# A change to a kernel

A Trainium2 kernel in raw Bass. Each change is traced through the code before it is run; then its result is given, and at the end why.

## The inputs

From the reference program:

~~~python
kernel_name = 'mk_xattn_seq_d4_seqx_r4_62b66b'
~~~

The reference program's inputs, by name, type and shape:

~~~text
x: float32 [4, 512, 256]
ctx_768: float32 [4, 64, 192]
L0_xattn_pre_w1: float32 [192, 256]
L0_xattn_pre_w2: float32 [256, 256]
L0_xattn_norm_w: float32 [4, 256]
L0_xattn_in_proj_w: float32 [4, 1024, 256]
L0_xattn_conv_w: float32 [4, 512, 4]
L0_xattn_conv_b: float32 [4, 512]
L0_xattn_x_proj_w: float32 [4, 48, 512]
L0_xattn_dt_proj_w: float32 [4, 512, 16]
L0_xattn_dt_proj_b: float32 [4, 512]
L0_xattn_A_log: float32 [4, 512, 16]
L0_xattn_D_param: float32 [4, 512]
L0_xattn_out_proj_w: float32 [4, 256, 512]
L0_xattn_final_norm_w: float32 [256]
L1_xattn_ln1_w: float32 [256]
L1_xattn_ln1_b: float32 [256]
L1_xattn_ln2_w: float32 [256]
L1_xattn_ln2_b: float32 [256]
L1_xattn_ln3_w: float32 [256]
L1_xattn_ln3_b: float32 [256]
L1_xattn_sa_qw: float32 [256, 256]
L1_xattn_sa_qb: float32 [256]
L1_xattn_sa_kw: float32 [256, 256]
L1_xattn_sa_kb: float32 [256]
L1_xattn_sa_vw: float32 [256, 256]
L1_xattn_sa_vb: float32 [256]
L1_xattn_sa_pw: float32 [256, 256]
L1_xattn_sa_pb: float32 [256]
L1_xattn_ca_qw: float32 [256, 256]
L1_xattn_ca_qb: float32 [256]
L1_xattn_ca_kw: float32 [256, 192]
L1_xattn_ca_kb: float32 [256]
L1_xattn_ca_vw: float32 [256, 192]
L1_xattn_ca_vb: float32 [256]
L1_xattn_ca_pw: float32 [256, 256]
L1_xattn_ca_pb: float32 [256]
L1_xattn_fc1_w: float32 [1024, 256]
L1_xattn_fc1_b: float32 [1024]
L1_xattn_fc2_w: float32 [256, 1024]
L1_xattn_fc2_b: float32 [256]
L2_xattn_wq1: float32 [256, 1024]
L2_xattn_wk1: float32 [256, 1024]
L2_xattn_wv1: float32 [256, 1024]
L2_xattn_wo1: float32 [1024, 256]
L2_xattn_g1: float32 [256]
L2_xattn_b1: float32 [256]
L2_xattn_wq2: float32 [256, 1024]
L2_xattn_wk2: float32 [192, 1024]
L2_xattn_wv2: float32 [192, 1024]
L2_xattn_wo2: float32 [1024, 256]
L2_xattn_g2: float32 [256]
L2_xattn_b2: float32 [256]
L2_xattn_w_ff: float32 [256, 2048]
L2_xattn_b_ff: float32 [2048]
L2_xattn_w_out: float32 [1024, 256]
L2_xattn_b_out: float32 [256]
L2_xattn_g3: float32 [256]
L2_xattn_b3: float32 [256]
L3_xattn_ln1_g: float32 [256]
L3_xattn_ln1_b: float32 [256]
L3_xattn_ln2_g: float32 [256]
L3_xattn_ln2_b: float32 [256]
L3_xattn_ln3_g: float32 [256]
L3_xattn_ln3_b: float32 [256]
L3_xattn_sa_wq: float32 [256, 1024]
L3_xattn_sa_wk: float32 [256, 1024]
L3_xattn_sa_wv: float32 [256, 1024]
L3_xattn_sa_wo: float32 [1024, 256]
L3_xattn_sa_bo: float32 [256]
L3_xattn_ca_wq: float32 [256, 1024]
L3_xattn_ca_wk: float32 [192, 1024]
L3_xattn_ca_wv: float32 [192, 1024]
L3_xattn_ca_wo: float32 [1024, 256]
L3_xattn_ca_bo: float32 [256]
L3_xattn_ff_w1: float32 [256, 2048]
L3_xattn_ff_b1: float32 [2048]
L3_xattn_ff_w2: float32 [1024, 256]
L3_xattn_ff_b2: float32 [256]
~~~

## The kernel

This version passes the check below. Parts that the changes do not touch are left out, as marked.

~~~python
import numpy as np
import concourse.bass as bass
from concourse import mybir
from contextlib import ExitStack
F32 = mybir.dt.float32
ALU = mybir.AluOpType
ACT = mybir.ActivationFunctionType
AX = mybir.AxisListType
P = 128
D = 256
KD = D // P
NB = 4
CTX = 192
EPS = 1e-5
START = 1
NPRE = 64
S0 = 512
T = NPRE + S0
# ... lines 19 to 22 left out
KI = DI // P
DS = 16
# ... lines 25 to 27 left out
EDGE = 2.0 ** -11
NBC = 2 * DS
# ... lines 30 to 36 left out
A_DTB = A_CB + KI
A_LOG = A_DTB + KI
A_COLS = A_LOG + KI * DS
B_OUT = 0
B_D = B_OUT + KI * D
B_COLS = B_D + KI
NXZ = 2 * KI
HK = KI // 2
HC = HK * T
NJ = 2 * DS
NDA = 4
NUH = 6
SLOT = [j % 6 for j in range(12)] + [j % 5 for j in range(NJ - 12)]
# ... lines 50 to 67 stand in the diff
    if isinstance(n, int):
        return prep * min(n + 1, NU) + end * max(n - 1, 0)
    return prep * (n + 1) + end * (n - 1)
def mamba_stack(nc, hT, IDENT, wa, wb, x_t, ctx_t, pre_w, ones, fin_norm):
    ctx = ExitStack()
    with ctx:
        def sb(name, shape, d=F32):
            return ctx.enter_context(nc.sbuf_tensor(name, shape, d))
        def sem(name):
            return ctx.enter_context(nc.semaphore(name))
        steps = []
        def step(name):
            steps.append(sem(name))
            return steps[-1]
        WA = sb("WA", [P, A_COLS])
# ... lines 83 to 85 left out
        EPSC = sb("EPSC", [P, 1])
        HN = sb("HN", [P, KD, T])
        RSTD = sb("RSTD", [P, T])
        XPAD = sb("XPAD", [P, KI, PAD + T])
        E = XPAD[:, :, 0:T]
        LG = sb("LG", [P, KI, T])
        XS = sb("XS", [P, 2 * KI * T])
        ZS = sb("ZS", [P, 2 * KI * T])
        DT = sb("DT", [P, 2 * KI * T])
        DTX = sb("DTX", [P, 2 * KI * T])
        NEGA = sb("NEGA", [P, 2 * KI * DS])
        ALOG = sb("ALOG", [P, KI * DS])
        BCF = sb("BCF", [NXP, T])
        BC = sb("BC", [P, NBB, 2, T])
        bc_rows = nc.dram_tensor("bc_rows", (2, NBC * T), F32, kind="Internal").ap()
# ... lines 101 to 107 left out
        s_wa = sem("s_wa")
# ... lines 109 to 112 left out
        s_full = step("s_full")
        s_free = step("s_free")
        s_sq = step("s_sq")
        s_rstd = step("s_rstd")
        s_hn = step("s_hn")
        s_xi = step("s_xi")
        s_z = step("s_z")
        s_conv = step("s_conv")
        s_xs = step("s_xs")
        s_bcf = step("s_bcf")
# ... lines 123 to 128 stand in the diff
        s_scan = step("s_scan")
        s_hc = step("s_hc")
        s_y = step("s_y")
        s_gate = step("s_gate")
        s_add = step("s_add")
        s_oc = step("s_oc")
        s_yv = step("s_yv")
        s_tail = step("s_tail")
        s_dv = step("s_dv")
        s_ac = step("s_ac")
# ... lines 139 to 151 left out
        with nc.Block() as block:
            @block.sync
            def _(sp):
                for s in steps:
                    sp.sem_inc(s, START)
        with nc.Block() as block:
            @block.sync
            def _(sp):
                sp.dma_start(ONES[:, :], ones).then_inc(s_const, 16)
                sp.dma_start(FIN[:, :], fin_norm).then_inc(s_const, 16)
                sp.dma_start(hT[:, :, :].rearrange("p k (b t) -> p k b t", t=T)[:, 0, :, NPRE:T],
                             x_t[:, 0, :, :]).then_inc(s_h, 16)
                sp.dma_start(hT[:, :, :].rearrange("p k (b t) -> p k b t", t=T)[:, 1, :, NPRE:T],
                             x_t[:, 1, :, :]).then_inc(s_h, 16)
                sp.dma_start(XS[:, 0:2 * NB * NPRE], ctx_t).then_inc(s_h, 16)
                sp.dma_start(ZS[:, 0:2 * 2 * D], pre_w).then_inc(s_h, 16)
                def layer(w, n):
                    return w[bass.ds(n // NB, 1), :, :].rearrange("o p c -> (o p) c")
# ... lines 170 to 175 stand in the diff
                        sp.wait_ge(s_tail, START + n)
                    sp.dma_start(WB[:, :], layer(wb, n)).then_inc(s_wb, 16)
                def load_state(n, s):
                    if s >= NBB or not isinstance(n, int) or n:
                        sp.wait_ge(s_hc, START + n * NJ + 2 * (s - NBB + 1))
                    row = bc_rows[bass.ds(n % 2, 1), 2 * s * T:(2 * s + 2) * T]
                    sp.dma_start(BC[:, s % NBB, :, :].rearrange("p a t -> p (a t)"),
                                 row.broadcast_to([P, 2 * T])).then_inc(s_bc[s % NBB], 16)
                def store_rows(n):
                    sp.wait_ge(s_bcf, START + n + 1)
                    sp.dma_start(bc_rows[bass.ds(n % 2, 1), :].rearrange("o (r t) -> (o r) t", t=T),
                                 BCF[0:NBC, :]).then_inc(s_rows, 16)
                    sp.wait_ge(s_rows, 16 * n + 16)
                def body(n, scan, prep, end):
                    if not scan:
                        if prep:
# ... lines 192 to 198 left out
                    for s in range(NBB, DS):
                        load_state(n, s)
                        if s == 12 and end:
                            load_b(n)
                    if prep:
# ... lines 204 to 208 left out
                windows(sp, body, NU - 2)
            @block.tensor
            def _(pe):
                pe.wait_ge(s_const, 32)
                pe.wait_ge(s_h, 64)
                ctx_in = XS[:, 0:2 * NB * NPRE].rearrange("p (k n) -> p k n", k=2)
# ... lines 215 to 222 left out
                mid = LG[:, 0:2, 0:256]
# ... lines 224 to 232 left out
                def body(n, scan, prep, end):
                    uses, base = window_uses(prep, end), before(n, N_PREP, N_END)
                    par = n % 2
                    nxt = n + 1
                    npar = nxt % 2
                    done = [0]
                    def use(kind, i):
                        assert uses[done[0]] == (kind, i)
                        if scan or end or done[0]:
# ... lines 242 to 249 left out
                    def prep_step(kind, i):
                        use(kind, i)
                        if kind == "ms":
                            pe.wait_ge(s_sq, START + nxt + 1)
                            for k in range(KD):
                                mm = halves(P, ONES[:, :], cut(HN[:, k, :]), k == 0, k == KD - 1)
                        if kind == "xz":
                            if i == 0:
                                pe.wait_ge(s_wa, 16 * nxt + 16)
                                pe.wait_ge(s_hn, START + nxt + 1)
                            for k in range(KD):
                                mm = halves(P, w_in[:, k, i * P:(i + 1) * P], cut(HN[:, k, :]), k == 0, k == KD - 1)
                        if kind == "xp":
                            pe.wait_ge(s_xs, START + nxt + 1)
                            for k in range(KI):
                                mm = halves(NXP, w_xp[:, k, :],
                                            lambda a, k=k: XS[:, bass.ds(npar * (KI * T) + k * T + a * HT, HT)],
                                            k == 0, k == KI - 1)
                        if kind == "dt":
                            if i == 0:
                                pe.wait_ge(s_bcf, START + nxt + 1)
                            mm = halves(P, w_dto[:, i * P:(i + 1) * P], cut(BCF[NBC:NXP, :]), True, True)
                        mm.then_inc(s_full, 1)
                    def add_up(s, h, first_of):
                        j = 2 * s + h
                        pe.wait_ge(s_hc, START + first_of * NJ + j + 1)
                        for a, b in YSEG:
                            mm = pe.matmul(Y[:, h * YHALF + a:h * YHALF + b], IDENT[:, :], UH[:, SLOT[j], a:b],
                                           start=(s == 0), stop=(s == DS - 1))
                        mm.then_inc(s_y, 1)
                    def project(m):
                        use("O", m)
                        if m == 0:
                            pe.wait_ge(s_yv, START + n)
                            pe.wait_ge(s_wb, 16 * n)
                        for k in range(KI):
                            mm = halves(P, w_out[:, k, m * P:(m + 1) * P], cut(LG[:, k, :]), k == 0, k == KI - 1)
                        mm.then_inc(s_full, 1)
                    for s in range(DS):
# ... lines 289 to 306 stand in the diff
                    pe.wait_ge(s_sq, START + NU + b + 1)
                    pe.wait_ge(s_free, START + ALL + b)
                    for k in range(KD):
                        for a in range(2):
                            mm = pe.matmul(PAIR[:, a, 0:256], ONES[:, :], HN[:, k, a * 256:(a + 1) * 256], start=(k == 0), stop=(k == KD - 1))
                    mm.then_inc(s_full, 1)
            @block.scalar
            def _(act):
                links = [0]
                act.preload_act_table_set("silu_and_others")
                for m in range(KD):
                    act.wait_ge(s_pmm, START + m + 1)
                    act.activation(LG[:, m, 0:256], Y[:, 512 * m:512 * m + 256], ACT.Silu).then_inc(s_pact, 1)
                hv = hT[:, :, :].rearrange("p k (b t) -> p k b t", t=T)
                act.wait_ge(s_pmm, START + 2 * KD)
                for m in range(KD):
                    act.activation(hv[:, m, :, 0:NPRE],
                                   Y[:, 1024 + 512 * m:1024 + 512 * m + 256].rearrange("p (b t) -> p b t", b=NB),
                                   ACT.Copy).then_inc(s_pact, 1)
                act.preload_act_table_set("natural_log_exp_and_others")
                def body(n, scan, prep, end):
                    uses, base = window_uses(prep, end), before(n, N_PREP, N_END)
                    par = n % 2
                    nxt = n + 1
# ... lines 331 to 337 stand in the diff
                        ins.then_inc(s_ac, 1)
                        if wait:
                            act.wait_ge(s_ac, START + nxt * k0 + step[0])
                    def full(kind, i):
                        act.wait_ge(s_full, START + base + uses.index((kind, i)) + 1)
                    def squares():
                        if end:
                            act.wait_ge(s_tail, START + n - 1)
                        if not scan:
                            act.wait_ge(s_pact, START + 2 * KD)
                            act.wait_ge(s_h, 64)
                        act.activation(HN[:, :, :], hT[:, :, bass.ds(hb, T)], ACT.Square).then_inc(s_sq, 1)
                    def prep_read(kind, i):
                        full(kind, i)
                        if kind == "ms":
                            own(act.activation(half(RSTD[:, :]), pair, ACT.Ln, bias=EPSC[:, 0:1]))
                            act.sem_inc(s_free, 1)
                            act.activation(RSTD[:, :], RSTD[:, :], ACT.Exp, scale=-0.5).then_inc(s_rstd, 1)
                        if kind == "xz" and i < KI:
                            act.activation(half(XPAD[:, i, PAD:PAD + T]), pair, ACT.Copy).then_inc(s_xi, 1)
                            act.wait_ge(s_xi, START + nxt * KI + i + 1)
                            act.sem_inc(s_free, 1)
                        if kind == "xz" and i >= KI:
                            if i == KI and end:
                                act.wait_ge(s_yv, START + n)
                            act.activation(half(ZS[:, bass.ds(off + (i - KI) * T, T)]), pair, ACT.Copy).then_inc(s_z, 1)
                            act.wait_ge(s_z, START + nxt * KI + i - KI + 1)
                            act.sem_inc(s_free, 1)
                        if kind == "xp":
                            if scan:
                                act.wait_ge(s_rows, 16 * nxt)
                            act.activation(half(BCF[:, :]), PAIR[0:NXP, :, 0:HT], ACT.Copy).then_inc(s_bcf, 1)
                            act.wait_ge(s_bcf, START + nxt + 1)
                            act.sem_inc(s_free, 1)
                        if kind == "dt":
                            if i == 0:
                                act.wait_ge(s_conv, START + nxt * KI + KI)
                            bias = WA[:, A_DTB + i:A_DTB + i + 1]
# ... lines 376 to 388 stand in the diff
                        own(act.activation(XS[:, bass.ds(off, KI * T)], XS[:, bass.ds(off, KI * T)], ACT.Silu), wait=False)
                        own(act.activation(ZS[:, bass.ds(off, KI * T)], ZS[:, bass.ds(off, KI * T)], ACT.Silu))
                        act.sem_inc(s_xs, 1)
                        act.preload_act_table_set("natural_log_exp_and_others")
                    def decay(s, h):
                        j = 2 * s + h
                        if j >= NDA or end:
                            act.wait_ge(s_scan, START + n * NJ + j - NDA + 1)
                        for c in range(HK):
                            cc = h * HK + c
                            ins = act.activation(DA[:, j % NDA, c * T + 1:(c + 1) * T],
# ... lines 400 to 408 stand in the diff
                            act.wait_ge(s_add, START + (n - 1) * KD + m)
                        elif prep:
                            act.wait_ge(s_hn, START + n + 2)
                        act.activation(half(RSTD[:, :]), pair, ACT.Copy).then_inc(s_oc, 1)
                        act.wait_ge(s_oc, START + (n - 1) * KD + m + 1)
# ... lines 414 to 435 stand in the diff
                for b in range(NB):
                    act.wait_ge(s_tail, START + NU)
                    if b:
                        act.wait_ge(s_fin, START + b)
                    act.activation(HN[:, :, 0:S0], hT[:, :, b * T + NPRE:(b + 1) * T], ACT.Square).then_inc(s_sq, 1)
                    act.wait_ge(s_full, START + ALL + b + 1)
                    act.activation(RSTD[:, 0:S0].rearrange("p (a n) -> p a n", a=2), PAIR[:, :, 0:256], ACT.Ln,
                                   bias=EPSC[:, 0:1]).then_inc(s_free, 1)
                    act.wait_ge(s_free, START + ALL + b + 1)
                    act.activation(RSTD[:, 0:S0], RSTD[:, 0:S0], ACT.Exp, scale=-0.5).then_inc(s_rstd, 1)
            @block.gpsimd
            def _(pool):
                pool.memset(EPSC[:, :], EPS).then_inc(s_zero, 1)
                pool.memset(DA[:, :, :], 0.0).then_inc(s_zero, 1)
                def body(n, scan, prep, end):
                    if not scan:
                        return
                    for j in range(NJ):
                        pool.wait_ge(s_scan, START + n * NJ + j + 1)
                        h = UH[:, SLOT[j], :].rearrange("p (c t) -> p c t", c=HK)
                        pool.tensor_tensor(h, h, BC[:, (j // 2) % NBB, 1, :].unsqueeze(1).broadcast_to([P, HK, T]),
                                           ALU.mult).then_inc(s_hc, 1)
                windows(pool, body)
            @block.vector
            def _(dve):
                def body(n, scan, prep, end):
                    par = n % 2
                    nxt = n + 1
                    npar = nxt % 2
                    off = npar * (KI * T)
                    eoff = off
                    hb = (nxt % NB) * T
# ... lines 468 to 470 left out
                    def own(ins):
                        step[0] += 1
                        ins.then_inc(s_dv, 1)
                        dve.wait_ge(s_dv, START + start + step[0])
                    def norm():
                        dve.wait_ge(s_rstd, START + nxt + 1)
                        dve.wait_ge(s_wa, 16 * nxt + 16)
                        for k in range(KD):
                            ins = dve.scalar_tensor_tensor(out=HN[:, k, :], in0=hT[:, k, bass.ds(hb, T)],
                                                           scalar=WA[:, A_NORM + k:A_NORM + k + 1],
                                                           in1=RSTD[:, :], op0=ALU.mult, op1=ALU.mult)
                        ins.then_inc(s_hn, 1)
                    def conv(c):
                        if c == 0:
                            own(dve.memset(XPAD[:, :, 0:PAD], 0.0))
                        dve.wait_ge(s_xi, START + nxt * KI + c + 1)
                        dst = XS[:, bass.ds(off + c * T, T)]
                        w = WA[:, A_CONV + c * DC:A_CONV + (c + 1) * DC]
                        own(dve.tensor_scalar(dst, XPAD[:, c, 0:T], w[:, 0:1], WA[:, A_CB + c:A_CB + c + 1], ALU.mult, ALU.add))
                        for j in range(1, DC):
                            ins = dve.scalar_tensor_tensor(out=dst, in0=XPAD[:, c, j:j + T], scalar=w[:, j:j + 1],
                                                           in1=dst, op0=ALU.mult, op1=ALU.add)
# ... lines 493 to 514 stand in the diff
                            dve.wait_ge(s_bc[s % NBB], 16 * (n * (DS // NBB) + s // NBB + 1))
                        if BEFORE[j] >= 0 or end:
                            dve.wait_ge(s_y, START + n * NJ + BEFORE[j] + 1)
                        u = UH[:, SLOT[j], :].rearrange("p (c t) -> p c t", c=HK)
                        x = DTX[:, bass.ds(par * (KI * T) + (j % 2) * HC, HC)].rearrange("p (c t) -> p c t", c=HK)
                        dve.tensor_tensor(u, x, BC[:, (j // 2) % NBB, 0, :].unsqueeze(1).broadcast_to([P, HK, T]),
                                          ALU.mult).then_inc(s_u, 1)
                    def recur(j):
                        dve.wait_ge(s_u, START + n * NJ + j + 1)
                        dve.wait_ge(s_da, START + n * NJ + j + 1)
                        dve.tensor_tensor_scan(UH[:, SLOT[j], :], DA[:, j % NDA, :], UH[:, SLOT[j], :], 0.0,
                                               ALU.mult, ALU.add).then_inc(s_scan, 1)
                    def gate():
                        dve.wait_ge(s_y, START + n * NJ)
                        dve.wait_ge(s_wb, 16 * n)
                        for c in range(KI):
                            y = (c // HK) * YHALF + (c % HK) * T
                            own(dve.scalar_tensor_tensor(out=LG[:, c, :], in0=XS[:, bass.ds(eoff + c * T, T)],
                                                         scalar=WB[:, B_D + c:B_D + c + 1], in1=Y[:, y:y + T],
                                                         op0=ALU.mult, op1=ALU.add))
                        dve.sem_inc(s_gate, 1)
                        dve.tensor_tensor(LG[:, :, :], LG[:, :, :],
                                          ZS[:, bass.ds(eoff, KI * T)].rearrange("p (c t) -> p c t", c=KI),
                                          ALU.mult).then_inc(s_yv, 1)
                    def add(m):
                        dve.wait_ge(s_oc, START + (n - 1) * KD + m + 1)
                        h = hT[:, m, bass.ds(((n - 1) % NB) * T, T)]
                        dve.tensor_tensor(h, h, RSTD[:, :], ALU.add).then_inc(s_add, 1)
                        dve.wait_ge(s_add, START + (n - 1) * KD + m + 1)
                        if m == KD - 1:
                            dve.sem_inc(s_tail, 1)
                    if scan:
                        dve.wait_ge(s_dt, START + n + 1)
# ... lines 548 to 558 stand in the diff
                            gate()
                        if end and s in (4, 6):
# ... lines 561 to 568 stand in the diff
                    dve.wait_ge(s_rstd, START + NU + b + 1)
                    for k in range(KD):
                        ins = dve.scalar_tensor_tensor(out=hT[:, k, b * T + NPRE:(b + 1) * T], in0=hT[:, k, b * T + NPRE:(b + 1) * T],
                                                       scalar=FIN[:, k:k + 1], in1=RSTD[:, 0:S0], op0=ALU.mult, op1=ALU.mult)
                    ins.then_inc(s_fin, 1)
CTX_C = CTX
NT = 3
NH = 16
HD = 64
HP = NH // 2
SC = 64
FF = 1024
KF = FF // P
# ... lines 582 to 586 left out
V_BK = V_BQ + 2 * HP
V_BV = V_BK + 2 * HP
V_BO = V_BV + 2 * HP
V_BF = V_BO + 2 * KD
# ... lines 591 to 596 left out
def transformer_layers(nc, hT, IDENT, vecs, whp, wo, wff, ctx_t, ones, out):
    ctx = ExitStack()
    with ctx:
# ... lines 600 to 604 left out
        def step(name):
            steps.append(sem(name))
            return steps[-1]
        ONES = sb("ONES2", [P, P])
        EPSC = sb("EPSC2", [P, 1])
        VEC = sb("VEC", [P, V_COLS])
# ... lines 611 to 683 left out
        s_ac = step("t_scalar_steps")
        s_out = sem("t_out_stored")
        XADD = 3 * NB * KD
        with nc.Block() as block:
            @block.sync
            def _(sp):
                for s in steps:
                    sp.sem_inc(s, START)
        with nc.Block() as block:
            @block.sync
            def _(sp):
                sp.dma_start(ONES[:, :], ones).then_inc(s_const, 16)
                sp.dma_start(CTX[:, :, :], ctx_t.rearrange("p (k n) -> p k n", k=KD)).then_inc(s_const, 16)
                def pair(l, cross, h2, sub, first):
                    if not first:
                        sp.wait_ge(s_whpu, START + l * 2 * HP + cross * HP + h2 * 2 + sub - 1)
                    sp.dma_start(WHP[:, sub, :],
                                 whp[bass.ds(l * 2 * HP + cross * HP + h2 * 2 + sub, 1), :, :].rearrange("o p c -> (o p) c")
                                 ).then_inc(s_whp[sub], 16)
                def layer(l, first):
                    if not first:
                        sp.wait_ge(s_x, START + l * XADD)
                    sp.dma_start(VEC[:, :], vecs[bass.ds(l, 1), :, :].rearrange("o p c -> (o p) c")).then_inc(s_vec, 16)
# ... lines 707 to 709 left out
                    sp.dma_start(WFF[:, :], wff[bass.ds(l, 1), :, :].rearrange("o p c -> (o p) c")).then_inc(s_wff, 16)
                    with sp.Fori(1 if first else 0, 2 * HP // 2) as h2:
# ... lines 712 to 714 left out
                with sp.Fori(1, NT) as l:
                    layer(l, False)
                sp.wait_ge(s_x, START + NT * XADD)
                sp.dma_start(out[:, 0, :, :], xv[:, 0, :, :]).then_inc(s_out, 16)
                sp.dma_start(out[:, 1, :, :], xv[:, 1, :, :]).then_inc(s_out, 16)
                sp.wait_ge(s_out, 32)
            @block.gpsimd
            def _(pool):
# ... lines 723 to 725 left out
                def load_wo(n):
                    pool.dma_start(WO[:, :], wo[bass.ds(n, 1), :, :].rearrange("o p c -> (o p) c")).then_inc(s_wo, 16)
# ... lines 728 to 735 left out
            def _(pe):
# ... lines 737 to 748 left out
                def self_body(l, h2, sub, b):
                    it = l * HP * NB + h2 * 2 * NB + sub * NB + b
                    w = wq[sub]
                    for j in range(3):
# ... lines 753 to 759 left out
                        for k in range(KD):
                            mm = pe.matmul(PS[:, 6 + j % 2, :], w[:, k, j * P:(j + 1) * P], HN[:, k, bass.ds(b * S0, S0)],
# ... lines 762 to 862 left out
                def project(l, cross):
                    pe.wait_ge(s_wo, 16 * (2 * l + cross + 1))
                    if cross:
                        pe.wait_ge(s_ca, START + (l + 1) * HP * NB)
                    else:
                        pe.wait_ge(s_at, START + (l + 1) * HP * NB)
                    for b in range(NB):
                        for m in range(KD):
                            for h in range(HP):
                                mm = pe.matmul(PS[:, 2 * b + m, :], wo_s[:, h, m * P:(m + 1) * P],
                                               ATT[:, (h * NB + b) * S0:(h * NB + b + 1) * S0], start=(h == 0), stop=(h == HP - 1))
                            mm.then_inc(s_op, 1)
                def feed_forward(l):
                    with pe.Fori(0, NB) as b:
                        it = l * NB + b
                        def first(f):
# ... lines 879 to 884 left out
                            for g in range(2):
                                for k in range(KD):
                                    mm = pe.matmul(PS[:, 2 * (f % 2) + g, :], w1[:, k, g * FF + f * P:g * FF + (f + 1) * P],
                                                   HN[:, k, bass.ds(b * S0, S0)], start=(k == 0), stop=(k == KD - 1))
# ... lines 889 to 905 left out
                with pe.Fori(0, NT) as l:
# ... lines 907 to 911 left out
                    project(l, 0)
                    norm_all(l, 1)
                    pairs(lambda h2, sub: cross_pair(l, h2, sub))
                    project(l, 1)
# ... lines 916 to 918 left out
            def _(act):
                act.wait_ge(s_zero, START + 3)
                def norm_all(l, w):
# ... lines 922 to 925 left out
                    for b in range(NB):
                        act.wait_ge(s_var, START + n + b + 1)
                        act.activation(LRS[:, b, :], PS[:, 4 + b, :], ACT.Ln, bias=EPSC[:, 0:1]).then_inc(s_ac, 1)
                        act.wait_ge(s_ac, START + n + b + 1)
                        act.activation(LRS[:, b, :], LRS[:, b, :], ACT.Exp, scale=-0.5).then_inc(s_rstd, 1)
                def self_body(l, h2, sub, b):
# ... lines 932 to 934 left out
                    act.activation(QK[:, 1, :], PS[:, 7, :], ACT.Identity, bias=VEC[:, bass.ds(V_BK + hp, 1)]).then_inc(s_kv, 1)
                    act.wait_ge(s_pj, START + 3 * it + 3)
                    act.activation(QK[:, 2, :], PS[:, 6, :], ACT.Identity, bias=VEC[:, bass.ds(V_BV + hp, 1)]).then_inc(s_kv, 1)
                    for i in range(NI):
                        if i == 1:
                            act.wait_ge(s_vt, START + it + 1)
                            act.activation(VN[:, :, :], PS[:, 7, :].rearrange("p (t m) -> p t m", t=QT), ACT.Copy).then_inc(s_vn, 1)
                        act.wait_ge(s_mx, START + it * NI + i + 1)
                        act.wait_ge(s_tp, START + (it * NI + i - 2 if i >= 3 else it * NI))
                        act.activation(PB[:, i % 3, :], PS[:, i % 3, :], ACT.Exp, bias=STAT[:, 0, i:i + 1],
                                       accum_out=STAT[:, 1, i:i + 1]).then_inc(s_p, 1)
                def cross_pair(l, h2, sub):
# ... lines 947 to 949 left out
                    for j in range(2):
                        r = slice(j * HD, (j + 1) * HD)
                        ins = act.activation(KB[r, :, r], PS[r, 7, 0:NB * SC].rearrange("p (b m) -> p b m", b=NB), ACT.Identity,
                                             bias=VEC[r, bass.ds(V_BK + HP + hp, 1)])
                    ins.then_inc(s_ck, 1)
                    for j in range(2):
                        r, c = slice(j * HD, (j + 1) * HD), slice(j * HD, (j + 1) * HD)
                        ins = act.activation(VB[r, :, c], PS[r, 6, :].rearrange("p (b m) -> p b m", b=NB)[:, :, c], ACT.Copy)
                    ins.then_inc(s_cv, 1)
                    def exps(b):
                        act.wait_ge(s_cx, START + it * NB + b + 1)
                        act.activation(PB[:, b % 2, :], PB[:, b % 2, :], ACT.Exp).then_inc(s_ce, 1)
                    def turned(b):
# ... lines 963 to 965 left out
                        act.activation(PT[:, b % 2, :], PS[:, 4 + b % 2, :], ACT.Copy).then_inc(s_ctr, 1)
                    def output(b):
                        act.wait_ge(s_co, START + it * NB + b + 1)
                        act.activation(ATT[:, bass.ds(hp * (NB * S0) + b * S0, S0)], PS[:, 6 + b % 2, :], ACT.Identity,
                                       bias=VEC[:, bass.ds(V_BV + HP + hp, 1)]).then_inc(s_ca, 1)
# ... lines 971 to 977 left out
                def feed_forward(l):
                    with act.Fori(0, NB) as b:
                        it = l * NB + b
                        for f in range(KF):
                            act.wait_ge(s_fa, START + it * KF + f + 1)
                            act.wait_ge(s_fm, START + (it * KF + f - 1 if f >= 2 else it * KF))
                            act.activation(GE[:, f % 2, :], PS[:, 2 * (f % 2) + 1, :], ACT.Gelu,
                                           bias=VEC[:, V_BF + KF + f:V_BF + KF + f + 1]).then_inc(s_fg, 1)
# ... lines 986 to 999 left out
            def _(dve):
# ... lines 1001 to 1003 left out
                def norm_all(l, w):
# ... lines 1005 to 1008 left out
                    for b in range(NB):
                        dve.wait_ge(s_mean, START + n + b + 1)
                        for k in range(KD):
                            ins = dve.tensor_tensor(HN[:, k, b * S0:(b + 1) * S0], xv[:, k, b, :], PS[:, b, :], ALU.subtract)
                        ins.then_inc(s_cent, 1)
                    step = 0
                    for b in range(NB):
                        dve.wait_ge(s_rstd, START + n + b + 1)
                        for k in range(KD):
                            v = HN[:, k, b * S0:(b + 1) * S0]
                            c = V_LNG + w * KD + k
                            dve.scalar_tensor_tensor(out=v, in0=v, scalar=VEC[:, c:c + 1], in1=LRS[:, b, :],
                                                     op0=ALU.mult, op1=ALU.mult).then_inc(s_dv, 1)
                            step += 1
                        for k in range(KD):
# ... lines 1024 to 1026 left out
                            ins = dve.tensor_scalar(v, v, VEC[:, c:c + 1], None, ALU.add)
                        ins.then_inc(s_hn, 1)
                    assert step == K_NORM
                def self_body(l, h2, sub, b):
# ... lines 1031 to 1034 left out
                    dve.tensor_scalar(QK[:, 0, :], PS[:, 6, :], VEC[:, bass.ds(V_BQ + hp, 1)], VEC[:, V_SCALE:V_SCALE + 1],
                                      ALU.add, ALU.mult).then_inc(s_q, 1)
# ... lines 1037 to 1050 left out
                    dve.tensor_tensor(OV[:, :, :].rearrange("p t (j d) -> p (t j) d", j=2),
                                      PS[:, 5, :].rearrange("p (i d) -> p i d", i=NI),
                                      STAT[:, 2, :].unsqueeze(2).broadcast_to([P, NI, HD]), ALU.mult).then_inc(s_ov, 1)
                    dve.wait_ge(s_ot, START + it + 1)
                    dve.tensor_copy(ATT[:, bass.ds(hp * (NB * S0) + b * S0, S0)], PS[:, 6, :]).then_inc(s_at, 1)
                def cross_pair(l, h2, sub):
# ... lines 1057 to 1060 left out
                    def own(ins):
                        step[0] += 1
                        ins.then_inc(s_dv, 1)
                        dve.wait_ge(s_dv, START + start + step[0])
                    def query(b):
# ... lines 1066 to 1068 left out
                        dve.tensor_scalar(QC[:, b % 2, :], PS[:, b % 2, :], VEC[:, bass.ds(V_BQ + HP + hp, 1)],
                                          VEC[:, V_SCALE:V_SCALE + 1], ALU.add, ALU.mult).then_inc(s_cqr, 1)
                    def items(ap):
                        return ap.rearrange("p (i d) -> p i d", i=NI)
                    def shift(b):
# ... lines 1074 to 1077 left out
                        own(dve.tensor_reduce(st, items(PS[:, 2 + b % 2, :]), AX.X, ALU.max))
                        dve.tensor_tensor(items(PB[:, b % 2, :]), items(PS[:, 2 + b % 2, :]),
                                          st.unsqueeze(2).broadcast_to([P, NI, HD]), ALU.subtract).then_inc(s_cx, 1)
                    def normalise(b):
                        dve.wait_ge(s_ce, START + it * NB + b + 1)
                        s, r = STAT[:, 3 * (b % 2) + 1, :], STAT[:, 3 * (b % 2) + 2, :]
                        own(dve.tensor_reduce(s, items(PB[:, b % 2, :]), AX.X, ALU.add))
                        own(dve.reciprocal(r, s))
                        own(dve.tensor_tensor(items(PB[:, b % 2, :]), items(PB[:, b % 2, :]),
                                              r.unsqueeze(2).broadcast_to([P, NI, HD]), ALU.mult))
                        dve.sem_inc(s_cp, 1)
# ... lines 1089 to 1096 left out
                def add(l, w):
                    for b in range(NB):
                        for m in range(KD):
                            dve.wait_ge(s_op, START + (2 * l + w) * NB * KD + b * KD + m + 1)
                            c = V_BO + w * KD + m
                            dve.scalar_tensor_tensor(out=xv[:, m, b, :], in0=PS[:, 2 * b + m, :], scalar=VEC[:, c:c + 1],
                                                     in1=xv[:, m, b, :], op0=ALU.add, op1=ALU.add).then_inc(s_x, 1)
                def feed_forward(l):
                    with dve.Fori(0, NB) as b:
                        it = l * NB + b
                        for f in range(KF):
# ... lines 1108 to 1111 left out
                            dve.scalar_tensor_tensor(out=GG[:, f % 2, :], in0=PS[:, 2 * (f % 2), :],
                                                     scalar=VEC[:, V_BF + f:V_BF + f + 1], in1=GE[:, f % 2, :],
                                                     op0=ALU.add, op1=ALU.mult).then_inc(s_fm, 1)
                        dve.wait_ge(s_fo, START + it + 1)
                        for m in range(KD):
                            xb = hT[:, m, bass.ds(b * T + NPRE, S0)]
                            dve.scalar_tensor_tensor(out=xb, in0=PS[:, 4 + m, :], scalar=VEC[:, V_BE + m:V_BE + m + 1],
                                                     in1=xb, op0=ALU.add, op1=ALU.add).then_inc(s_x, 1)
                with dve.Fori(0, NT) as l:
# ... lines 1121 to 1125 left out
                    add(l, 0)
# ... lines 1127 to 1130 left out
                    add(l, 1)
                    norm_all(l, 2)
                    feed_forward(l)
def build(nc, a, out):
    ctx = ExitStack()
    with ctx:
# ... lines 1137 to 1139 left out
        with nc.Block() as block:
            @block.sync
            def _(sp):
                sp.dma_start(IDENT[:, :], a["ident"]).then_inc(s_id, 16)
                sp.wait_ge(s_id, 16)
# ... lines 1145 to 1155 left out
def _mamba_arrays(w):
    wa, wb = [], []
    for l in range(NL):
        xp = w["x_proj_w"][l]
        bc = xp[DR:].reshape(2, DS, DI).transpose(1, 0, 2).reshape(NBC, DI)
        wa.append(np.concatenate([
            _chunks(w["in_proj_w"][l].T), _chunks(np.concatenate([bc, xp[:DR]]).T),
# ... lines 1163 to 1166 left out
def _layer_arrays(kw):
# ... lines 1168 to 1170 left out
    layers.append(dict(
# ... lines 1172 to 1177 left out
        scale=(D // NH) ** -0.5))
    h = lambda n: kw["L2_xattn_" + n]
    layers.append(dict(
# ... lines 1181 to 1183 left out
        scale=HD ** -0.5))
    f = lambda n: kw["L3_xattn_" + n]
    layers.append(dict(
# ... lines 1187 to 1189 left out
        w2=f("ff_w2"), b2=f("ff_b2"), scale=HD ** -0.5))
    vecs, whp, wo, wff = [], [], [], []
    for a in layers:
        cols = a["gains"] + a["shifts"] + [a["qkv_b"][c][x] for x in range(3) for c in range(2)] + a["o_b"] + [a["b1"], a["b2"]]
        vecs.append(np.concatenate([_chunks(c) for c in cols] + [np.full((P, 1), a["scale"], np.float32)], axis=1))
# ... lines 1195 to 1200 left out
def kernel(**inputs):
# ... lines 1202 to 1218 left out
    aps = {n: nc.dram_tensor(n, a.shape, mybir.dt.from_np(a.dtype), kind="ExternalInput").ap() for n, a in arrays.items()}
    out = nc.dram_tensor("y_t", (P, KD, NB, S0), F32, kind="ExternalOutput").ap()
# ... lines 1221 to 1224 left out
~~~

## The check

Each version is built for the chip and then run in the instruction-level simulator with its race detector on. The run must end, and the outputs must be finite and agree with the reference within bounds. A version can fail by a data race, a semaphore race, a deadlock, NaN or inf, wrong values, a read of memory that it has not written, or a refusal by the build. The simulator fills memory that was never written with NaN and refuses most reads of bytes that still belong to an earlier tile.

## Change 1, to the kernel above

~~~diff
--- before.py
+++ after.py
@@ -50,18 +50,15 @@
 BEFORE = [max(i for i in range(-NJ, j) if SLOT[i % NJ] == SLOT[j]) for j in range(NJ)]
 YSEG = [(0, 512), (512, 1024), (1024, HC)]
 YHALF = 1536
-PREP_SLOTS = ([(0, ("ms", 0))] + [(2 + m // 2, ("xz", m)) for m in range(NXZ)]
-              + [(10, ("xp", 0))] + [(10, ("dt", 0))] + [(11, ("dt", c)) for c in range(1, KI)])
+PREP_SLOTS = ([(0, ("ms", 0)), (2, ("xz", 0))] + [(1 + m, ("xz", m)) for m in range(1, NXZ)]
+              + [(10, ("xp", 0))] + [(11 + c // 2, ("dt", c)) for c in range(KI)])
 END_SLOTS = [(3, ("O", 0)), (5, ("O", 1))]
+SOFTPLUS = {(12, 1): (0, False), (13, 0): (0, True), (13, 1): (KD, False), (14, 0): (KD, True)}
 NBB = 4
 def window_uses(prep, end):
-    uses = []
-    for s in range(DS):
-        if prep:
-            uses += [u for at, u in PREP_SLOTS if at == s]
-        if end:
-            uses += [u for at, u in END_SLOTS if at == s]
-    return uses
+    return [u for s in range(DS) for u in slot_uses(s, prep, end)]
+def slot_uses(s, prep, end):
+    return ([u for at, u in PREP_SLOTS if at == s and prep] + [u for at, u in END_SLOTS if at == s and end])
 N_PREP = len(PREP_SLOTS)
 N_END = len(END_SLOTS)
 def before(n, prep, end):
@@ -123,6 +120,7 @@
         s_rows = sem("s_rows")
         s_bc = [sem("s_bc%d" % i) for i in range(NBB)]
         s_sp = step("s_sp")
+        s_nega = step("s_nega")
         s_dt = step("s_dt")
         s_da = step("s_da")
         s_u = step("s_u")
@@ -170,6 +168,7 @@
                 def load_a(n):
                     if not isinstance(n, int) or n:
                         sp.wait_ge(s_dt, START + n)
+                        sp.wait_ge(s_nega, START + n)
                     sp.dma_start(WA[:, :], layer(wa, n)).then_inc(s_wa, 16)
                 def load_b(n):
                     if not isinstance(n, int) or n:
@@ -289,18 +288,16 @@
                         if end and s == 0:
                             for h in range(2):
                                 add_up(DS - 1, h, n - 1)
-                        if prep:
-                            for at, u in PREP_SLOTS:
-                                if at == s:
-                                    prep_step(*u)
-                        if end:
-                            for at, (_, m) in END_SLOTS:
-                                if at == s:
-                                    project(m)
-                        if scan and s:
-                            if s == 1 and end:
-                                pe.wait_ge(s_gate, START + n)
-                            for h in range(2):
+                        slot = slot_uses(s, prep, end)
+                        if scan and s == 1 and end:
+                            pe.wait_ge(s_gate, START + n)
+                        for h in range(2):
+                            for kind, i in slot[0:1] if h == 0 else slot[1:]:
+                                if kind == "O":
+                                    project(i)
+                                else:
+                                    prep_step(kind, i)
+                            if scan and s:
                                 add_up(s - 1, h, n)
                 windows(pe, body)
                 for b in range(NB):
@@ -331,7 +328,7 @@
                     npar = nxt % 2
                     off = npar * (KI * T)
                     hb = (nxt % NB) * T
-                    k0 = 9
+                    k0 = 10
                     step = [0]
                     def own(ins, wait=True):
                         step[0] += 1
@@ -376,13 +373,16 @@
                             act.activation(half(DT[:, bass.ds(off + i * T, T)]), pair, ACT.Relu, bias=bias)
                             own(act.activation(E[:, i, :].rearrange("p (a n) -> p a n", a=2), pair, ACT.Abs, bias=bias))
                             act.sem_inc(s_free, 1)
+                            if i % 2:
+                                two = slice(i - 1, i + 1)
+                                own(act.activation(E[:, two, :], E[:, two, :], ACT.Exp, scale=-1.0))
+                                if end and i == 1:
+                                    act.wait_ge(s_tail, START + n)
+                                act.activation(LG[:, two, :], E[:, two, :], ACT.Ln, bias=1.0).then_inc(s_sp, 1)
                             if i == KI - 1:
-                                own(act.activation(E[:, :, :], E[:, :, :], ACT.Exp, scale=-1.0))
-                                if end:
-                                    act.wait_ge(s_tail, START + n)
                                 own(act.activation(ALOG[:, :], WA[:, A_LOG:A_COLS], ACT.Exp))
-                                act.activation(NEGA[:, bass.ds(npar * (KI * DS), KI * DS)], ALOG[:, :], ACT.Copy, scale=-1.0)
-                                act.activation(LG[:, :, :], E[:, :, :], ACT.Ln, bias=1.0).then_inc(s_sp, 1)
+                                act.activation(NEGA[:, bass.ds(npar * (KI * DS), KI * DS)], ALOG[:, :], ACT.Copy,
+                                               scale=-1.0).then_inc(s_nega, 1)
                     def silus():
                         act.preload_act_table_set("silu_and_others")
                         act.wait_ge(s_conv, START + (nxt + 1) * KI)
@@ -400,9 +400,6 @@
                                                  DT[:, bass.ds(par * (KI * T) + cc * T + 1, T - 1)], ACT.Exp,
                                                  scale=NEGA[:, bass.ds(par * (KI * DS) + cc * DS + s, 1)])
                         ins.then_inc(s_da, 1)
-                    def state(s):
-                        for h in range(2):
-                            decay(s, h)
                     def out_copy(m):
                         full("O", m)
                         if m:
@@ -414,22 +411,23 @@
                         act.sem_inc(s_free, 1)
                     if scan:
                         act.wait_ge(s_dt, START + n + 1)
-                        state(0)
+                        act.wait_ge(s_nega, START + n + 1)
+                        decay(0, 0)
+                        decay(0, 1)
                     for s in range(DS):
-                        if scan and s + 1 < DS:
-                            state(s + 1)
                         if prep and s == 0:
                             squares()
                         if prep and s == 9:
                             silus()
-                        if prep:
-                            for at, u in PREP_SLOTS:
-                                if at == s:
-                                    prep_read(*u)
-                        if end:
-                            for at, (_, m) in END_SLOTS:
-                                if at == s:
-                                    out_copy(m)
+                        slot = slot_uses(s, prep, end)
+                        for h in range(2):
+                            if scan and s + 1 < DS:
+                                decay(s + 1, h)
+                            for kind, i in slot[0:1] if h == 0 else slot[1:]:
+                                if kind == "O":
+                                    out_copy(i)
+                                else:
+                                    prep_read(kind, i)
                     assert not prep or step[0] == k0, step
                 act.wait_ge(s_zero, START + 2)
                 windows(act, body)
@@ -493,22 +491,24 @@
                             if j < DC - 1:
                                 own(ins)
                         ins.then_inc(s_conv, 1)
-                    def softplus(k):
-                        if k == 0:
-                            dve.wait_ge(s_sp, START + nxt + 1)
+                    def softplus(k, part_two):
+                        if not part_two:
+                            dve.wait_ge(s_sp, START + nxt * (KI // KD) + k // KD + 1)
                         o = off + k * T
                         dt = DT[:, bass.ds(o, KD * T)].rearrange("p (c t) -> p c t", c=KD)
                         e, ln, part = E[:, k:k + KD, :], LG[:, k:k + KD, :], HN[:, :, :]
-                        own(dve.tensor_scalar(part, e, -0.5, 1.0, ALU.mult, ALU.add))
-                        own(dve.tensor_tensor(part, part, e, ALU.mult))
-                        own(dve.scalar_tensor_tensor(out=part, in0=e, scalar=EDGE, in1=part, op0=ALU.is_lt, op1=ALU.mult))
-                        own(dve.scalar_tensor_tensor(out=ln, in0=e, scalar=EDGE, in1=ln, op0=ALU.is_ge, op1=ALU.mult))
-                        own(dve.tensor_tensor(dt, dt, part, ALU.add))
-                        own(dve.tensor_tensor(dt, dt, ln, ALU.add))
-                        own(dve.tensor_tensor(DTX[:, bass.ds(o, KD * T)], DT[:, bass.ds(o, KD * T)],
-                                              XS[:, bass.ds(o, KD * T)], ALU.mult))
-                        if k:
-                            dve.sem_inc(s_dt, 1)
+                        if not part_two:
+                            own(dve.tensor_scalar(part, e, -0.5, 1.0, ALU.mult, ALU.add))
+                            own(dve.tensor_tensor(part, part, e, ALU.mult))
+                            own(dve.scalar_tensor_tensor(out=part, in0=e, scalar=EDGE, in1=part, op0=ALU.is_lt, op1=ALU.mult))
+                        else:
+                            own(dve.scalar_tensor_tensor(out=ln, in0=e, scalar=EDGE, in1=ln, op0=ALU.is_ge, op1=ALU.mult))
+                            own(dve.tensor_tensor(dt, dt, part, ALU.add))
+                            own(dve.tensor_tensor(dt, dt, ln, ALU.add))
+                            own(dve.tensor_tensor(DTX[:, bass.ds(o, KD * T)], DT[:, bass.ds(o, KD * T)],
+                                                  XS[:, bass.ds(o, KD * T)], ALU.mult))
+                            if k:
+                                dve.sem_inc(s_dt, 1)
                     def drive(j):
                         if j % 2 == 0:
                             s = j // 2
@@ -548,11 +548,13 @@
                         drive(0)
                         drive(1)
                     for s in range(DS):
-                        if scan:
-                            for j in (2 * s, 2 * s + 1):
-                                if j + 2 < NJ:
-                                    drive(j + 2)
-                                recur(j)
+                        for h in range(2):
+                            if scan:
+                                if s + 1 < DS:
+                                    drive(2 * s + h + 2)
+                                recur(2 * s + h)
+                            if prep and (s, h) in SOFTPLUS:
+                                softplus(*SOFTPLUS[s, h])
                         if prep and s == 1:
                             norm()
                         if end and s == 1:
@@ -561,8 +563,6 @@
                             add((s - 4) // 2)
                         if prep and 5 <= s < 5 + KI:
                             conv(s - 5)
-                        if prep and s in (13, 14):
-                            softplus(KD * (s - 13))
                     assert step[0] == (k_end if end else 0) + (k_prep if prep else 0), step
                 windows(dve, body)
                 for b in range(NB):
~~~

### Trace

1. Hunks in order.
- Slot tables: `PREP_SLOTS` spreads the `xz` uses over s=2..8 and the `dt` uses over 11 and 12. `SOFTPLUS` and `slot_uses` are new.
- Semaphores: `s_nega` is created by `step`.
- SP: `load_a` also waits on `s_nega` before overwriting WA.
- PE: uses interleave with `add_up` per half h; the `s_gate` wait moves ahead of the halves.
- ACT: `k0` 9 → 10. Exp and Ln run per pair of chunks on E and LG, and `s_sp` rises twice per window. NEGA gets its own increment, and `state` is gone.
- ACT body: `squares` and `silus` precede the decays of the slot; decays and reads alternate by h.
- DVE: `softplus` is cut into two parts placed by `SOFTPLUS`, after `recur`; the old calls at 13 and 14 go.

2. Sizes: KD=2. A_LOG and NXZ are in units of KI, `YHALF`=1536 and HC=HK*T lies between 1024 and 1536, so with T=576 HK=2, HC=1152 and KI=4. NXZ=8. The new prep list is ms@0; xz0 and xz1@2; xz2..xz7@3..8; xp@10; dt0, dt1@11; dt2, dt3@12. That is 14 entries, as before, so `N_PREP` is unchanged. With `end`, slot 3 is [xz2, O0] and slot 5 is [xz4, O1]. No slot exceeds two entries; `slot[0:1]` and `slot[1:]` visit each once, in the order of `window_uses`. PE's assert `uses[done[0]] == (kind, i)` and ACT's `uses.index` agree on it. In an end-only window O0 sits alone in half 0 on both engines.

3. Do the ACT own counts match? ms gives 1, silus 2, four Abs 4, two Exp 2, ALOG 1: total 10, equal to `k0 = 10`. The two Ln and the Copy are not `own`. On DVE, softplus still has 3+4 own steps for each k, 14 in all, so `k_prep` in the omitted lines keeps its total. Part one precedes part two for both k.

4. `s_sp` values. In window nxt, Ln for i=1 makes START+2*nxt+1 and i=3 makes START+2*nxt+2. DVE waits `START + nxt * (KI // KD) + k // KD + 1`: +1 for k=0, +2 for k=2. At nxt=0 these are 2 and 3; at nxt=5, 12 and 13. Only ACT increments, in order, so a wait cannot be met by the wrong chunk.

5. Does splitting E and LG expose a chunk early? Abs i=0 and i=1 are `own` with a wait, so Exp on `E[:, 0:2, :]` sees both; Exp is also waited on before Ln. DVE then works on E, LG and DT chunks 0 and 1 while ACT writes chunks 2 and 3. E's chunk stride is PAD+T and each chunk covers 0:T, so the pairs are disjoint. Relu has no increment, but Abs, Exp and Ln follow it on ACT's queue, which the Trainium skill's PSUM page calls strict FIFO, and a later Ln carries the DVE signal. Queue order alone is not data visibility: the Abs `own` following each Relu is waited on, and engine-side completion follows that order. Closed.

6. LG against its older users. Window n's projection of n-1 reads LG, and `s_tail` reaches START+n only after both adds, hence after both O projections. `if end and i == 1: act.wait_ge(s_tail, START + n)` precedes the first Ln and therefore the one for i=3. DVE reaches the second add at s=6, long before `softplus` at (12,1), so this wait makes no cycle. In window 0, with `end` false, nothing projects from LG; the preamble's `mid` reads end before ACT's early `s_pmm` wait.

7. HN serves as `part` across two slots. Part one for k=0 writes it at (12,1), part two reads it at (13,0), and k=2 overwrites at (13,1). Between them DVE runs only scan instructions on UH, DA, BC and DTX. PE's last HN read is xz7; the `s_sp` wait follows ACT's `full` of dt1, which PE issues and completes after xz7. ACT's next write is `squares` of the following window, now ahead of decay(1,0), but the block `if scan:` already waits `s_dt` START+n+1, raised after part two of k=2. The wait there on `s_tail` START+n-1 concerns the prior window's adds. Closed.

8. NEGA and WA. Formerly NEGA preceded the single `s_sp` and so `s_dt` covered it. Now the Copy comes after the last Ln, so `s_dt` might rise first. Readers: `act.wait_ge(s_nega, START + n + 1)` precedes decay(0,0); the Copy for index n is the (n+1)th increment. WA's last reader is the ALOG Exp, waited on before the Copy; `sp.wait_ge(s_nega, START + n)` gates the reload in `load_a(n)` after n increments. ACT increments without needing SP's reload, so no cycle arises.

9. XPAD: E is an alias. xz0 and xz1 at s=2 overwrite it after the ACT window-start `s_dt` wait, so prior softplus reads are over. dt Abs writes follow `s_conv` START+nxt*KI+KI. Conv c at DVE s=5..8 needs xz c, read by ACT at s=2,2,3,4. The ZS write at xz4 is behind `s_yv` START+n, and silus at s=9 follow xz7 at s=8.

10. Deadlock by interleaving? From j=12 slots repeat every five, so `drive(j+2)` needs y(j-3). At (s,1) that is y(2s-2), issued by PE at (s,0) after its first use.
- s=2,3: drive(7) needs y1, drive(8) y2 after xz0, which needs `s_hn` from norm at DVE s=1.
- (4,1): drive(11) needs y5 after O0; O0 needs the free of xz2, read by ACT at (3,0).
- (7,0): drive(16) needs y10 after xz5, which needs O1 freed; out_copy(1) needs add(0), done at DVE s=4.
- (10,1): drive(23) needs y18 after xp; xp needs silus, which need conv(3) at DVE s=8.
- (11,1): drive(25) needs y20 after dt0, which needs xp copied at ACT (10,0), after decay 22 needing scan 18.
- (12,1): drive(27) needs y22 after dt2, which needs dt1 freed at ACT (11,1), after decay 25 needing scan 21.
- softplus at (12,1) needs only that same ACT position.
- (13,1): softplus for k=2 needs dt3 at ACT (12,1); PE issues it after add_up of j=22, and decay 27 there needs scan 23.
Every need points to earlier work. SP's `load_state` positions are unmoved, and `s_rows` concerns the preceding index's finished store.

11. Y and banks: the `s_gate` wait still precedes add_up(0,0) at s==1, and slot 1 holds no use. PAIR reuse stays guarded by `s_free`, with the body of `use` partly left out but driven by the same use order. No PSUM address changes.

12. Operand rules: the new Exp and Ln take three-dimensional SBUF views of [128, 2, 576] with immediate scale and bias, within what the Trainium skill's ScalarE page allows. The Abs, Exp, Ln and Copy functions keep the previously loaded set; silus still restore it at s=9. The semaphore count grows by one, and SBUF does not grow.

13. Weighing: no fault was found. The riskiest new access is the NEGA Copy that now trails `s_sp`; the `s_nega` waits before decay(0,0) and before the WA reload close it. The remaining risk lies in the omitted lines of `use`, `windows` and SP's body. The forecast is a pass.

Verdict before the run: it passes the check (chance of passing: 90 in 100).

### Result

The version passed the check.

## Why change 1 passed

A near version failed with a data race:

~~~text
RaceCondition: Single-core race (core 0)
WRITE(WA) without proper synchronization with prior op READ(WA) which is Activation instruction #31, but this WRITE is only synchronized with Activation instructions through #30. The current op is SDMA packets on HWDGE queue of SP (qSPDynamicHW) engines 0,1,2,3,4,5,6,7,8,9,10,11,12,13,14,15 (#14 on engine 0).
Prior Instruction I-1364 : ACT Activation out=[dt.float32@ALOG_set:[[64, 128], [1, 64]]] in=[dt.float32@WA_set+2778:[[2842, 128], [1, 64]], 0, 1, 0] func=ActivationFunctionType.Exp  update:S[s_ac]++1
[cut]
~~~

From that version to this one:

~~~diff
--- before.py
+++ after.py
@@ -169,4 +169,5 @@
                     if not isinstance(n, int) or n:
                         sp.wait_ge(s_dt, START + n)
+                        sp.wait_ge(s_nega, START + n)
                     sp.dma_start(WA[:, :], layer(wa, n)).then_inc(s_wa, 16)
                 def load_b(n):
~~~

The easiest place to break was the reload of WA. The change moves the last read of WA, `own(act.activation(ALOG[:, :], WA[:, A_LOG:A_COLS], ACT.Exp))`, behind the second Ln, the one whose `.then_inc(s_sp, 1)` lets DVE start the softplus of the last two chunks. DVE can therefore raise `s_dt` while that Exp is still outstanding, so `sp.wait_ge(s_dt, START + n)` no longer covers it. In the kernel before the change the Exp was waited on before the Ln that raised `s_sp`, so `s_dt` did cover it.

The near version lacks only `sp.wait_ge(s_nega, START + n)`. Its message names the pair: the SP queue's WRITE(WA) against Activation #31, the Exp reading `WA_set+2778` and writing ALOG, with order only through #30 (likely the Ln before it).

The Exp is waited on through `s_ac`, and only then does the NEGA Copy raise `s_nega`. The prep for index n-1 makes the n-th increment, so START + n means the Exp that reads the `A_LOG` columns loaded by `load_a(n-1)` is finished. The deciding rule comes from the message and the code: an overwrite issued by another engine, with no barrier between, must wait on a signal that follows the last read. The wait `act.wait_ge(s_nega, START + n + 1)` covers NEGA's readers; a version without it was not run.

On a chip. No chip run of this version is shown, and a pass in the simulator leaves that open.

The trace in hindsight. The forecast was right. Step 8 decided it: it saw that `s_dt` might rise first, named the ALOG Exp as WA's last reader and closed it with the `load_a` wait, the line missing in the near version. One sentence of step 10 is too broad: the rule that drive(j+2) needs y(j-3) holds only from drive(17) on, because the first five slots after the switch still look six back, so drives 14, 15 and 16 need y8, y9 and y10. The step's own line for drive(16) has this right, and the rule only asks for a later result than the code does, so its conclusion stands. Recounted: 14 prep uses, 10 ACT own steps, `s_sp` targets 2 and 3 then 12 and 13, and drive(11), (16), (23), (25), (27) needing y5, y10, y18, y20, y22. Step 8's claim of no cycle rests partly on left-out lines placing `load_a`; steps 3 (`k_prep`), 10 (SP's body) and 11 (`use`) rest on others. Step 5's Relu visibility is an inference from queue order. The pass settles these for the simulator only.

To carry over. When a change splits a completion signal and moves a buffer's last read behind the signal that used to cover it, check that the reload of that buffer waits on a signal raised after that read.
